# A change to a kernel

A Trainium2 kernel in raw Bass. Each change is traced through the code before it is run; then its result is given, and at the end why.

## The inputs

The reference program's inputs, by name, type and shape:

~~~text
x: float32 [64, 256, 256]
ctx_1024: float32 [64, 120, 256]
mask_Bx1xS2_bk0: bool [64, 1, 120]
L0_xattn_W_out: float32 [256, 256]
L0_xattn_scale: float32 []
L0_xattn_log_C: float32 []
L0_ffn_cn_w1: float32 [256, 256]
L0_ffn_cn_b1: float32 [256]
L0_ffn_cn_w2: float32 [256, 128]
L0_ffn_cn_b2: float32 [128]
L0_ffn_cn_w3: float32 [128, 64]
L0_ffn_cn_b3: float32 [64]
L0_ffn_cn_w4: float32 [64, 1]
L0_ffn_cn_b4: float32 [1]
L0_ffn_gc_w1: float32 [256, 128]
L0_ffn_gc_b1: float32 [128]
L0_ffn_gc_w2: float32 [128, 64]
L0_ffn_gc_b2: float32 [64]
L0_ffn_gc_w3: float32 [64, 1]
L0_ffn_gc_b3: float32 [1]
L0_ffn_adaptive_range: float32 [1]
~~~

## The kernel

This version passes the check below. Parts that the changes do not touch are left out, as marked.

~~~python
from contextlib import ExitStack
import concourse.bass as bass
from concourse import mybir
ALU = mybir.AluOpType
ACT = mybir.ActivationFunctionType
AX = mybir.AxisListType
F32 = mybir.dt.float32
F16 = mybir.dt.float16
U8 = mybir.dt.uint8
P = 128
EPS = 1e-5
MASKED = -1e30
EXP_ROOM = 64.0
F_SCALE = 256.0
W_SCALE = 256.0
TINY = 1e-30
CT_LEAST = 1e-18
def xattn_ffn_kernel(nc, x, ctx, mask, W_out, scale, log_C,
                     cn_w1, cn_b1, cn_w2, cn_b2, cn_w3, cn_b3, cn_w4, cn_b4,
                     gc_w1, gc_b1, gc_w2, gc_b2, gc_w3, gc_b3, adaptive_range, out):
    NB, S, E = x.shape
    KEYS = ctx.shape[1]
    H, DH = 16, 16
    TT = S // P
    EK = E // P
    HALF = H // 2
    GROUPS4 = 4
    ROWS = 2 * DH
    HG = 4
    NG = H // HG
    SLOT = 2 * DH
    M2, M3 = cn_w2.shape[1], cn_w3.shape[1]
    G1, G2 = gc_w1.shape[1], gc_w2.shape[1]
    GROUP = 8
    CB = 2
    CT = CB * S
    CHUNKS = GROUP // CB
    CYCLES = 3
    PASSES = CYCLES * CHUNKS
    UPDATES = (CYCLES - 1) * CHUNKS
    LAG = 3
    XR = 16
    NLOAD = 4
    QR = 4
    VR = 4
    BANK = 512
    NGROUPS = NB // GROUP
    with ExitStack() as stack:
        def sb(name, shape, dt=F32):
            return stack.enter_context(nc.sbuf_tensor(name, shape, dt))
        def sem(name):
            return stack.enter_context(nc.semaphore(name))
# ... lines 53 to 103 left out
        SQ = 32
        QB = S // SQ
# ... lines 106 to 117 left out
        h2 = sb("h2", [P, 2, CT])
        h3 = sb("h3", [P, 2, S])
        coup = sb("coup", [P, 2, CT])
        move_u = sb("move_u", [P, EK, CT])
# ... lines 122 to 134 left out
        GT = TT * GROUP
        tok_th = sb("tok_th", [P, GT])
        tok_c = sb("tok_c", [P, CYCLES, GT])
        c12 = sb("c12", [P, GT])
        co_a2 = sb("co_a2", [P, GT])
        co_b2 = sb("co_b2", [P, GT])
        c3b2 = sb("c3b2", [P, GT])
        c3a2 = sb("c3a2", [P, GT])
        co_a3 = sb("co_a3", [P, GT])
        co_b3 = sb("co_b3", [P, GT])
        a3_r = sb("a3_r", [P, GT])
        b3_r = sb("b3_r", [P, GT])
        x_fac = sb("x_fac", [P, GT])
        x_add = sb("x_add", [P, GT])
        twisted = sb("twisted", [P, 2, TT, E])
        ps = stack.enter_context(nc.psum_tensor("ps", [P, 8, BANK], F32))
        ps_flat = ps[:].rearrange("p b n -> p (b n)")
        SCORE_BANK = 0
        PV_BANK = 4
        SIDE_BANK = 5
        TR_BANK = 6
        X_BANK = 7
        U_BANKS, V_BANKS = (0, 1), (2, 3)
        L2_BANKS = (4, 5)
        L3_BANK = TR_BANK
        SMALL_AT = S
        TOKEN_AT = S + 32
        L4_BANK = X_BANK
        L4_PAIR = (0, 1)
        def banks(first, n=1):
            return ps_flat[:, first * BANK:(first + n) * BANK]
        s_w = sem("s_w")
        s_mask = sem("s_mask")
        s_scal = sem("s_scal")
        s_ldx = [sem(f"s_ldx{n}") for n in range(NLOAD)]
        s_ldc = [sem(f"s_ldc{n}") for n in range(NLOAD)]
        s_st = [sem(f"s_st{n}") for n in range(XR)]
        s_pool0, s_vec0, s_act0, s_pe0 = sem("s_pool0"), sem("s_vec0"), sem("s_act0"), sem("s_pe0")
        s_va = [sem(f"s_va{n}") for n in range(VR)]
        s_stats = sem("s_stats")
        s_mv = sem("s_mv")
        s_var, s_var2 = sem("s_var"), sem("s_var2")
# ... lines 177 to 200 left out
        s_l2, s_h2 = sem("s_l2"), sem("s_h2")
        s_l3, s_h3 = sem("s_l3"), sem("s_h3")
        s_l4, s_th = sem("s_l4"), sem("s_th")
        s_ct = sem("s_ct")
        s_mvu, s_upd = sem("s_mvu"), sem("s_upd")
        s_mvv, s_vupd = sem("s_mvv"), sem("s_vupd")
        s_ztok = sem("s_ztok")
        s_ttok = sem("s_ttok")
        s_row = [sem(f"s_row{n}") for n in range(2)]
        s_coef = sem("s_coef")
# ... lines 211 to 216 left out
        COEFS = 16
        HIGH_AT = (2, 4)
        LOW_FIRST = {4: (0, 1)}
        LOW_LAST = {2: (0, 0), 4: (1, 0), 7: (1, 1)}
        SIDE_PRODUCTS = {4: (0, 0, 4), 5: (0, 4, 6), 6: (1, 0, 4), 7: (1, 4, 6)}
        SIDE_OUT = {5: 0, 7: 1}
        END_TW_DVE, END_TW_POOL = (0, 2, 4), (1, 3, 5, 6, 7)
        N_PARITY, N_MASK, N_BIAS, N_MAX, N_WO, N_ROW, N_SPREAD, N_SPLIT = 2, 3, 6, 11, 17, 18, 19, 28
        block = stack.enter_context(nc.Block())
        def col(ap):
            return ap.rearrange("(p a) -> p a", a=1)
# ... lines 228 to 246 left out
        def slots():
            for i in range(-2, NB + LAG):
                yield "attention", i
                done = i - LAG
                if done >= 0 and (done + 1) % GROUP == 0:
                    yield "ffn", done // GROUP
        def end_source(n, t):
            return xy[:, (NB - GROUP + n) % XR, t * E:(t + 1) * E]
        def end_twisted(n, t):
            return v_t[:].rearrange("p k (b e) -> p (k b) e", e=TT * E)[:, n, t * E:(t + 1) * E]
        def end_x(n, t):
            return f_t[:].rearrange("p k (b e) -> p (k b) e", e=TT * E)[:, n, t * E:(t + 1) * E]
        def after_ffn(i):
            return i >= GROUP + LAG and (i - LAG) % GROUP == 0
        def ahead_in_slot(i):
            if i < GROUP + LAG:
                return i + 2 if i >= 0 else None
            at = (i - LAG) % GROUP
            return None if at in (0, 1, 4) else i + 3 if at < 4 else i + 2
        def ahead_in_ffn(g):
            early = g * GROUP + GROUP + LAG
            return [b for b in range(early + 2, early + 5) if b < NB]
        def groups_before(i):
            return (i - LAG) // GROUP
        def uv_done(g, chunk):
            return 2 * EK * ((CHUNKS - 1) * g + chunk)
        def place(i):
            return (i - LAG) % GROUP if i >= LAG else None
        def paired(p):
            return p >= CHUNKS - 1
        def slot_of(p):
            return p // CHUNKS, p % CHUNKS
        @block.sync
        def _(eng):
            def load(b):
                if b >= XR:
                    eng.wait_ge(s_st[b % XR], 16 * (b // XR))
                if b >= NLOAD:
                    eng.wait_ge(s_stats, 2 * (b - NLOAD + 1))
                eng.dma_start(xy[:, b % XR, :], x[b].rearrange("(p t) e -> p (t e)", t=TT)) \
                   .then_inc(s_ldx[b % NLOAD], 16)
                if b >= NLOAD:
                    eng.wait_ge(s_ktr, b - NLOAD + 1)
                eng.dma_start(cbuf[:, b % NLOAD, :], ctx[b]).then_inc(s_ldc[b % NLOAD], 16)
            def load_values(b):
                if b < VR:
                    eng.wait_ge(s_pool0, 7)
                else:
                    eng.wait_ge(s_pv, 2 * (b - VR + 1))
                eng.dma_start(va[:, b % VR, :, 0:DH], ctx[b].rearrange("k (h d) -> k h d", d=DH)) \
                   .then_inc(s_va[b % VR], 16)
            def store(b):
                eng.wait_ge(s_res, 2 * (b + 1))
                eng.dma_start(out[b].rearrange("(p t) e -> p (t e)", t=TT), xy[:, b % XR, :]) \
                   .then_inc(s_st[b % XR], 16)
            def coupling_rows(g):
                if g:
                    eng.wait_ge(s_coef, COEFS * g)
                for p in range(UPDATES):
                    (cyc, chunk), turn = slot_of(p), UPDATES * g + p
                    eng.wait_ge(s_th, turn + 1)
                    for b in range(CB):
                        for t in range(TT):
# ... lines 310 to 342 left out
        def _(eng):
# ... lines 344 to 354 left out
            def query_scale(b):
                at = b % QR
                eng.wait_ge(s_mv, 2 * (b + 1))
                eng.tensor_scalar(var1[:, at, :], mv1[:, at, :, 1], EPS, None, ALU.add).then_inc(s_var, 1)
                eng.tensor_scalar(neg1[:, at, :], mv1[:, at, :, 0], -1.0, None, ALU.mult).then_inc(s_neg1, 1)
                eng.wait_ge(s_var, b + 1)
                eng.tensor_tensor(rstd1[:, at, :], var1[:, at, :], minus_half[:], ALU.pow).then_inc(s_rstd, 1)
            def query_hat(b):
                at = b % QR
                if b >= QR:
                    eng.wait_ge(s_qtr, b - QR + 1)
                eng.wait_ge(s_rstd, b + 1)
                eng.wait_ge(s_neg1, b + 1)
                for t in range(TT):
                    eng.tensor_scalar(q_hat[:, at, t, :], xy[:, b % XR, t * E:(t + 1) * E],
                                      neg1[:, at, t:t + 1], rstd1[:, at, t:t + 1],
                                      ALU.add, ALU.mult).then_inc(s_qhat, 1)
            def norm_2_scale(b):
                at = b % XR
                eng.wait_ge(s_mv2, 2 * (b + 1))
                eng.tensor_scalar(var2[:, b % 2, :], mv2[:, b % 2, :, 1], EPS, None, ALU.add).then_inc(s_var2, 1)
                eng.tensor_scalar(neg2[:, at, :], mv2[:, b % 2, :, 0], -1.0, None, ALU.mult).then_inc(s_neg2, 1)
                eng.wait_ge(s_var2, b + 1)
                eng.tensor_tensor(rstd2[:, at, :], var2[:, b % 2, :], minus_half[:], ALU.pow).then_inc(s_rstd2, 1)
            def norm_2(b):
                at = b % XR
                eng.wait_ge(s_neg2, b + 1)
                if b:
                    eng.wait_ge(s_ftr, b)
                eng.wait_ge(s_rstd2, b + 1)
                for t in range(TT):
                    eng.tensor_scalar(f_hat[:, t, :], xy[:, at, t * E:(t + 1) * E],
                                      neg2[:, at, t:t + 1], rstd2[:, at, t:t + 1],
                                      ALU.add, ALU.mult).then_inc(s_fhat, 1)
            def coefficients(g):
                done = COEFS * g
                for parity_row in s_row:
                    eng.wait_ge(parity_row, 16 * CB * TT * (UPDATES // 2) * (g + 1))
                eng.wait_ge(s_gcs, g + 1)
                eng.wait_ge(s_tw, TT * GROUP * g)
                eng.wait_ge(s_fac, TT * GROUP * g)
                first = g * GROUP % XR
                def step(needs, out, *args, scalar=False):
                    nonlocal count
                    eng.wait_ge(s_coef, done + needs)
                    (eng.tensor_scalar if scalar else eng.tensor_tensor)(out, *args).then_inc(s_coef, 1)
                    count += 1
# ... lines 402 to 406 left out
                def tb(buf):
                    return buf[:].rearrange("p (t b) -> p t b", b=GROUP)
# ... lines 409 to 418 left out
                step(6, tb(co_a3), tb(co_a2), deviation, ALU.mult)
                eng.wait_ge(s_ttok, g + 1)
                step(0, c3, tok_th[:], c_tok[:, 0:1], 1.0, ALU.mult, ALU.mult, scalar=True)
                step(9, last_c, last_c, by_batch, ALU.add)
# ... lines 423 to 429 left out
            def twisted_part(b):
                if b >= 2:
                    eng.wait_ge(s_res, 2 * (b - 1))
                eng.wait_ge(s_coef, COEFS * (b // GROUP + 1))
                for t in range(TT):
                    one = t * GROUP + b % GROUP
                    eng.tensor_scalar(twisted[:, b % 2, t, :], xy[:, b % XR, t * E:(t + 1) * E],
                                      neg2[:, b % XR, t:t + 1], b3_r[:, one:one + 1],
                                      ALU.add, ALU.mult).then_inc(s_tw, 1)
            def x_part(b):
                for t in range(TT):
                    one = t * GROUP + b % GROUP
                    eng.wait_ge(s_tw, TT * b + t + 1)
                    eng.tensor_scalar(xy[:, b % XR, t * E:(t + 1) * E], xy[:, b % XR, t * E:(t + 1) * E],
                                      x_fac[:, one:one + 1], x_add[:, one:one + 1],
                                      ALU.mult, ALU.add).then_inc(s_fac, 1)
            def low_half(g, chunk, k):
                number = CHUNKS * g + chunk
                eng.wait_ge(s_fhi, number + 1)
                tok, slot = slice(chunk * CT, (chunk + 1) * CT), number % 2
                eng.tensor_tensor(f_hl[:, slot, 1, k], f_t[:, k, tok], f_hl[:, slot, 0, k], ALU.subtract) \
                   .then_inc(s_flo, 1)
# ... lines 452 to 489 left out
            eng.wait_ge(s_coef, COEFS * NGROUPS)
            eng.wait_ge(s_upd, EK * UPDATES * NGROUPS)
            eng.wait_ge(s_h1, EK * PASSES * NGROUPS)
            for n in END_TW_POOL:
                for t in range(TT):
# ... lines 495 to 499 left out
        def _(eng):
# ... lines 501 to 507 left out
            def attention_constants():
                eng.wait_ge(s_scal, 32)
                eng.tensor_scalar(u_scale[:], scal[:, 0:1], 1.0 / DH ** 0.5, None, ALU.mult) \
                   .then_inc(s_vec0, 1)
                eng.wait_ge(s_act0, 1)
                eng.tensor_scalar(shift[:], clip[:], -EXP_ROOM, 0.0, ALU.add, ALU.max).then_inc(s_vec0, 1)
                eng.wait_ge(s_pe0, 1)
                eng.wait_ge(s_vec0, 5)
                eng.tensor_scalar(exp_bias[:], banks(TR_BANK)[0:KEYS, 0:NB], MASKED, shift[0:KEYS, 0:1],
                                  ALU.mult, ALU.subtract).then_inc(s_vec0, 1)
            def weight_constants():
# ... lines 519 to 531 left out
                eng.wait_ge(s_pe0, 2)
                eng.tensor_copy(wo_t[:].rearrange("p k e -> p (k e)"), banks(X_BANK)).then_inc(s_vec0, 1)
            def coupling_constants():
                eng.wait_ge(s_vec0, N_WO)
                eng.tensor_scalar(ct_square[:], c_tok[:], c_tok[:, 0:1], None, ALU.mult).then_inc(s_ct, 1)
                eng.wait_ge(s_ct, 1)
                eng.tensor_scalar(ct_least[:], ct_square[:], CT_LEAST ** 2, 2 * CT_LEAST, ALU.is_lt, ALU.mult).then_inc(s_ct, 1)
                eng.wait_ge(s_ct, 2)
                eng.tensor_tensor(ct_safe[:], c_tok[:], ct_least[:], ALU.add).then_inc(s_ct, 1)
                eng.wait_ge(s_ct, 3)
                eng.tensor_scalar(ct_neg[:], ct_safe[:], -1.0, None, ALU.mult).then_inc(s_ct, 1)
                eng.reciprocal(ct_inv[:], ct_safe[:]).then_inc(s_ct, 1)
            def largest_weight():
                eng.wait_ge(s_pe0, 3)
                eng.tensor_reduce(w_row[:], banks(X_BANK)[0:1, 0:P], AX.X, ALU.max).then_inc(s_vec0, 1)
            def split_weights():
                eng.wait_ge(s_pe0, 4)
                eng.tensor_scalar(w_max[:], banks(X_BANK)[:, 0:1], TINY, None, ALU.max).then_inc(s_vec0, 1)
                eng.wait_ge(s_vec0, N_SPREAD)
                eng.reciprocal(w_inv[:], w_max[:]).then_inc(s_vec0, 1)
# ... lines 552 to 564 left out
            def stats(b):
                eng.wait_ge(s_ldx[b % NLOAD], 16 * (b // NLOAD + 1))
                if b:
                    eng.wait_ge(s_mv, 2 * b)
                for t in range(TT):
                    eng.bn_stats(stats1[:, t, :], xy[:, b % XR, t * E:(t + 1) * E]).then_inc(s_stats, 1)
                if b >= QR:
                    eng.wait_ge(s_qhat, 2 * (b - QR + 1))
                for t in range(TT):
                    eng.wait_ge(s_stats, 2 * b + t + 1)
                    eng.bn_aggr(mv1[:, b % QR, t, :], stats1[:, t, :]).then_inc(s_mv, 1)
            def queries_out(b):
                eng.wait_ge(s_qtr, b + 1)
                if b >= 2:
                    eng.wait_ge(s_score, 2 * (b - 1))
                eng.tensor_copy(q_t[:, b % 2].rearrange("p k q -> p (k q)"), banks(TR_BANK)).then_inc(s_qt, 1)
            def keys_out(b):
                eng.wait_ge(s_ktr, b + 1)
                eng.tensor_tensor(k_t[:, b % 2].rearrange("p o k n -> p o (k n)"),
                                  banks(TR_BANK)[:, 0:EK * KEYS].unsqueeze(1).to_broadcast([P, 2, EK * KEYS]),
                                  parity[:].unsqueeze(2).to_broadcast([P, 2, EK * KEYS]), ALU.mult).then_inc(s_kt, 1)
            def attn_out(b, n):
                eng.wait_ge(s_pv, 2 * b + n + 1)
                if b >= 2:
                    eng.wait_ge(s_on, b - 1)
                eng.transpose(o_t[:, b % 2, 2 * n:2 * n + 2].rearrange("p c q r -> p (c q r)"),
                              banks(PV_BANK)).then_inc(s_ot, 1)
            def divide(b):
                eng.wait_ge(s_ot, 2 * (b + 1))
                if b:
                    eng.wait_ge(s_on, b)
                eng.reciprocal(inv_sum[:], o_t[:, b % 2, :, :, DH]).then_inc(s_inv, 1)
                if b:
                    eng.wait_ge(s_oft, b)
                eng.wait_ge(s_inv, b + 1)
                eng.tensor_tensor(o_n[:].rearrange("p q k a d -> p (k a) q d"), o_t[:, b % 2, :, :, 0:DH],
                                  inv_sum[:].unsqueeze(3).to_broadcast([P, NG, QB, DH]), ALU.mult).then_inc(s_on, 1)
            def attn_features(b):
                eng.wait_ge(s_on, b + 1)
                if b:
                    eng.wait_ge(s_proj, TT * b)
                eng.transpose(of_t[:].rearrange("p k (q i) -> p q k i", i=SQ),
                              o_n[:].rearrange("p q k a d -> p q k (a d)")).then_inc(s_oft, 1)
            def residual(b):
                eng.wait_ge(s_proj, TT * (b + 1))
                eng.tensor_tensor(xy[:, b % XR, :], xy[:, b % XR, :], banks(X_BANK), ALU.add).then_inc(s_y, 1)
            def stats_2(b):
                eng.wait_ge(s_y, b + 1)
# ... lines 613 to 622 left out
            def high_half(g, chunk):
                number = CHUNKS * g + chunk
                eng.wait_ge(s_ft, 2 * (g * GROUP + (chunk + 1) * CB))
                if number >= 2:
                    eng.wait_ge(s_ul1, EK * (number - 1))
                eng.tensor_copy(f_hl[:, number % 2, 0], f_t[:, :, chunk * CT:(chunk + 1) * CT]).then_inc(s_fhi, 1)
            def side_out(g, m):
                eng.wait_ge(s_vec0, N_SPLIT)
                eng.wait_ge(s_sl1, EK * g + m + 1)
                if g:
                    eng.wait_ge(s_vupd, EK * (CHUNKS * (g - 1) + 1))
                    eng.wait_ge(s_mvu, EK * (UPDATES * (g - 1) + CHUNKS + 1))
                eng.tensor_scalar(v_t[:, m, 0:CT], banks(SIDE_BANK), uv_scale[:, 0:1], None, ALU.mult).then_inc(s_side, 1)
            def straight_first_out(g, m):
                eng.wait_ge(s_flo, EK * (CHUNKS * g + 1))
                eng.wait_ge(s_ul1, EK * CHUNKS * g + m + 1)
                eng.tensor_scalar(f_t[:, m, 0:CT], banks(U_BANKS[m]), uv_scale[:, 0:1], None, ALU.mult).then_inc(s_u0, 1)
            def shifted(turn, chunk, b, other):
                tok = slice((chunk * CB + b) * S, (chunk * CB + b + 1) * S)
                return (coup[:, turn % 2, b * S:(b + 1) * S].unsqueeze(1).to_broadcast([P, EK, S]),
                        r_batch[:, chunk * CB + b:chunk * CB + b + 1], other[:, :, tok], ALU.add, ALU.mult)
            def update_both(g, p):
                chunk = slot_of(p)[1]
                turn, number = UPDATES * g + p, CHUNKS * g + chunk
                tok = slice(chunk * CT, (chunk + 1) * CT)
                eng.wait_ge(s_th, turn + 1)
                eng.wait_ge(s_ratio, g + 1)
                if chunk == 0:
# ... lines 651 to 656 left out
                for b in range(CB):
                    eng.scalar_tensor_tensor(move_u[:, :, b * S:(b + 1) * S], *shifted(turn, chunk, b, v_t)).then_inc(s_mvu, 1)
                for b in range(CB):
                    eng.scalar_tensor_tensor(move_v[:, :, b * S:(b + 1) * S], *shifted(turn, chunk, b, f_t)).then_inc(s_mvv, 1)
                eng.wait_ge(s_mvu, CB * (turn + 1))
                eng.wait_ge(s_mvv, CB * (number + 1))
                for m in range(EK):
                    eng.scalar_tensor_tensor(f_t[:, m, tok], move_u[:, m, :], ct_safe[:, 0:1], f_t[:, m, tok],
# ... lines 665 to 668 left out
            def update_u(g, p):
                chunk = slot_of(p)[1]
                turn, number = UPDATES * g + p, CHUNKS * g + chunk
                tok = slice(chunk * CT, (chunk + 1) * CT)
                eng.wait_ge(s_th, turn + 1)
                eng.wait_ge(s_vupd, EK * (number + 1))
                eng.wait_ge(s_h1, EK * (PASSES * g + p + 1))
                eng.wait_ge(s_upd, EK * turn)
                for b in range(CB):
                    eng.scalar_tensor_tensor(move_u[:, :, b * S:(b + 1) * S], *shifted(turn, chunk, b, v_t)).then_inc(s_mvu, 1)
                eng.wait_ge(s_mvu, CB * (turn + 1))
                for m in range(EK):
                    eng.scalar_tensor_tensor(f_t[:, m, tok], move_u[:, m, :], ct_safe[:, 0:1], f_t[:, m, tok],
                                             ALU.mult, ALU.add).then_inc(s_upd, 1)
            def combine(b):
                eng.wait_ge(s_fac, TT * (b + 1))
                eng.wait_ge(s_tw, TT * (b + 1))
                q = E // 4
                y = xy[:, b % XR, :].rearrange("p (t a q) -> p t a q", t=TT, q=q)
                other = twisted[:, b % 2].rearrange("p t (a q) -> p t a q", q=q)
                eng.tensor_tensor(y[:, :, 0:4:3, :], y[:, :, 0:4:3, :], other[:, :, 2:0:-1, :], ALU.add).then_inc(s_res, 1)
                eng.tensor_tensor(y[:, :, 1:3, :], y[:, :, 1:3, :], other[:, :, 3::-3, :], ALU.subtract).then_inc(s_res, 1)
# ... lines 691 to 699 left out
                other = v_t[:].rearrange("p k (b t a q) -> p (k b) t a q", t=TT, a=4, q=q)[:, n]
                eng.tensor_tensor(y[:, :, 0:4:3, :], x_part[:, :, 0:4:3, :], other[:, :, 2:0:-1, :], ALU.add) \
                   .then_inc(s_res, 1)
                eng.tensor_tensor(y[:, :, 1:3, :], x_part[:, :, 1:3, :], other[:, :, 3::-3, :], ALU.subtract) \
                   .then_inc(s_res, 1)
            late = []
            for kind, i in slots():
                if i == 2 and kind == "attention":
                    split_weights()
                if kind == "attention":
                    new, nxt, here, old = ahead_in_slot(i), i + 1, i - 1, i - 2
                    if i == -2:
                        stats(0)
                        attention_constants()
                        stats(1)
                    if 0 <= here < NB:
                        attn_out(here, 0)
                    if 0 <= nxt < NB:
                        queries_out(nxt)
                    if new is not None and 2 <= new < NB:
                        stats(new)
                    if not after_ffn(i):
                        for b in late[:1]:
                            combine(b)
                    if place(i) in HIGH_AT:
                        high_half((i - LAG) // GROUP, HIGH_AT.index(place(i)))
                    if 0 <= nxt < NB:
                        keys_out(nxt)
                    if place(i) in SIDE_OUT:
                        side_out((i - LAG) // GROUP, SIDE_OUT[place(i)])
                    if 0 <= here < NB:
                        attn_out(here, 1)
                        divide(here)
                        attn_features(here)
                    if 0 <= old < NB:
                        residual(old)
                        stats_2(old)
                    if after_ffn(i):
                        for b in late[:1]:
                            combine(b)
# ... lines 740 to 745 left out
                else:
# ... lines 747 to 758 left out
                    for p in range(CHUNKS):
                        update_both(i, p)
                    for p in range(CHUNKS, UPDATES):
                        update_u(i, p)
                    late = list(range(i * GROUP, (i + 1) * GROUP))
            eng.wait_ge(s_coef, COEFS * NGROUPS)
            eng.wait_ge(s_mvu, EK * UPDATES * NGROUPS)
            for n in range(GROUP):
                if n in END_TW_DVE:
# ... lines 768 to 776 left out
        def _(eng):
            eng.wait_ge(s_scal, 32)
            eng.activation(clip[:], scal[:, 1:2], ACT.Exp).then_inc(s_act0, 1)
            def tanh(b, n):
                eng.wait_ge(s_score, 2 * b + n + 1)
                if b >= 2:
                    eng.wait_ge(s_pv, 2 * (b - 2) + n + 1)
                eng.activation(probs[:, b % 2, n * HALF:(n + 1) * HALF, :].rearrange("k h q -> k (h q)"),
                               banks(SCORE_BANK, 4)[0:KEYS, :], ACT.Tanh, scale=u_scale[0:KEYS, 0:1]).then_inc(s_tanh, 1)
            def exp(b, n):
                eng.wait_ge(s_tanh, 2 * b + n + 1)
                p = probs[:, b % 2, n * HALF:(n + 1) * HALF, :].rearrange("k h q -> k (h q)")
                eng.activation(p, p, ACT.Exp, scale=clip[0:KEYS, 0:1], bias=exp_bias[:, b:b + 1]).then_inc(s_exp, 1)
            def features(b):
                eng.wait_ge(s_ftr, b + 1)
                if b >= GROUP:
                    g, chunk = b // GROUP, b % GROUP // CB
                    eng.wait_ge(s_h1, EK * (PASSES * (g - 1) + (CYCLES - 1) * CHUNKS + chunk + 1))
                    eng.wait_ge(s_glob, 3 * g)
                at = b % GROUP
                for k in range(EK):
                    eng.activation(f_t[:, k, at * S:(at + 1) * S], banks(TR_BANK)[:, k * S:(k + 1) * S],
                                   ACT.Identity, scale=F_SCALE, accum_out=f_sum[:, k, at:at + 1]).then_inc(s_ft, 1)
            def gelu1(g, p, halves=range(EK)):
                (cyc, chunk), n = slot_of(p), PASSES * g + p
                if n >= 2:
                    eng.wait_ge(s_l2, n - 1)
                for m in halves:
                    if cyc == 0 and chunk == 0:
                        eng.wait_ge(s_w, n_weights)
                        eng.wait_ge(s_u0, EK * g + m + 1)
# ... lines 808 to 811 left out
                    else:
                        eng.wait_ge(s_upd, EK * (UPDATES * g + p - CHUNKS) + m + 1)
                        source, by = f_t[:, m, chunk * CT:(chunk + 1) * CT], 1.0
                    eng.activation(h1[:, p % 2, m, :], source, ACT.Gelu, bias=b1[:, m:m + 1], scale=by) \
                       .then_inc(s_h1, 1)
            def twisted_out(g, chunk, m):
                tok = slice(chunk * CT, (chunk + 1) * CT)
                eng.wait_ge(s_vec0, N_SPLIT)
                if g:
                    eng.wait_ge(s_upd, EK * (UPDATES * (g - 1) + CHUNKS + chunk + 1))
                eng.wait_ge(s_vl1, EK * ((CHUNKS - 1) * g + chunk - 1) + m + 1)
                eng.activation(v_t[:, m, tok], banks(V_BANKS[m]), ACT.Identity, scale=uv_scale[:, 0:1]).then_inc(s_uv, 1)
            def straight_out(g, chunk, m):
                tok = slice(chunk * CT, (chunk + 1) * CT)
                eng.wait_ge(s_flo, EK * (CHUNKS * g + chunk + 1))
                eng.wait_ge(s_ul1, EK * (CHUNKS * g + chunk) + m + 1)
                eng.activation(f_t[:, m, tok], banks(U_BANKS[m]), ACT.Identity, scale=uv_scale[:, 0:1]).then_inc(s_uv, 1)
            def gelu2(g, p):
                n = PASSES * g + p
                eng.wait_ge(s_l2, n + 1)
                if n >= 2:
                    eng.wait_ge(s_l3, n - 1)
                eng.activation(h2[:, p % 2, :], banks(L2_BANKS[p % 2]), ACT.Gelu, bias=b2[:, 0:1]).then_inc(s_h2, 1)
            def gelu3(g, p):
                n = PASSES * g + p
                eng.wait_ge(s_l3, n + 1)
                if p < 2:
                    if g:
                        eng.wait_ge(s_ztok, CHUNKS * g)
                elif p - 2 < UPDATES:
                    eng.wait_ge(s_l4, UPDATES * g + p - 1)
                else:
                    eng.wait_ge(s_ztok, CHUNKS * g + p - 1 - UPDATES)
                eng.activation(h3[:, p % 2, :], banks(L3_BANK)[:, 0:S], ACT.Gelu, bias=b3[:, 0:1]).then_inc(s_h3, 1)
            def tanh4(g, p):
                turn = UPDATES * g + p
                eng.wait_ge(s_l4, turn + 1)
                if turn >= 2:
                    eng.wait_ge(s_mvu, EK * (turn - 1))
                    eng.wait_ge(s_row[turn % 2], 16 * CB * TT * (turn // 2))
                    before, cyc_before = (turn - 2) // UPDATES, (turn - 2) % UPDATES // CHUNKS
                    if cyc_before == 0:
                        eng.wait_ge(s_mvv, EK * (CHUNKS * before + (turn - 2) % UPDATES + 1))
                source = ps[:, L4_PAIR[0]:L4_PAIR[1] + 1, 0:S] if paired(p) else ps[:, L4_BANK, :].rearrange("p (b s) -> p b s", b=CB)
                eng.activation(coup[:, turn % 2, :].rearrange("p (b s) -> p b s", b=CB), source, ACT.Tanh, scale=0.5,
                               bias=half_b4[:, 0:1]).then_inc(s_th, 1)
            def token_tanh(g):
                eng.wait_ge(s_ztok, CHUNKS * (g + 1))
                eng.wait_ge(s_coef, COEFS * g)
                eng.activation(tok_th[:], banks(TR_BANK)[:, TOKEN_AT:TOKEN_AT + GT], ACT.Tanh, scale=0.5,
                               bias=half_b4[:, 0:1]).then_inc(s_ttok, 1)
            eng.wait_ge(s_vec0, N_BIAS)
            for kind, i in slots():
                if kind == "attention":
                    first = i >= GROUP + LAG and (i - LAG) % GROUP == 0
                    last = i >= LAG and (i - LAG + 1) % GROUP == 0
                    if 0 <= i < NB and not first:
                        tanh(i, 0)
                    if 0 <= i - 1 < NB and not first:
                        exp(i - 1, 1)
                    if 0 <= i < NB and not first:
                        tanh(i, 1)
                    if 0 <= i < NB:
                        exp(i, 0)
                    if 0 <= i - LAG < NB:
                        features(i - LAG)
                    if last and i < NB:
                        exp(i, 1)
                else:
                    early = i * GROUP + GROUP + LAG
                    glob = banks(TR_BANK)[:, SMALL_AT:SMALL_AT + 3 * GROUP]
                    eng.wait_ge(s_glob, 3 * i + 1)
                    eng.activation(gh1[:], glob[:, 0:GROUP], ACT.Gelu, bias=gb1[:, 0:1], scale=1.0 / (S * F_SCALE)) \
                       .then_inc(s_gact, 1)
                    gelu1(i, 0)
                    eng.wait_ge(s_glob, 3 * i + 2)
                    eng.activation(gh2[0:G2, :], glob[0:G2, GROUP:2 * GROUP], ACT.Gelu, bias=gb2[0:G2, 0:1]) \
                       .then_inc(s_gact, 1)
                    twisted_out(i, 1, 0)
                    twisted_out(i, 1, 1)
# ... lines 892 to 894 left out
                    eng.wait_ge(s_gcs, i)
                    eng.activation(gth[:], glob[:, 2 * GROUP:3 * GROUP], ACT.Tanh, scale=0.5,
                                   bias=half_gb3[:, 0:1]).then_inc(s_gact, 1)
                    gelu1(i, 1, [1])
# ... lines 899 to 924 left out
                    gelu2(i, 4)
                    gelu1(i, 5, [1])
                    for p in range(CHUNKS + 1, PASSES + 1):
                        if p - 2 < UPDATES:
                            tanh4(i, p - 2)
                        if p <= UPDATES:
                            gelu3(i, p - 1)
                            gelu1(i, p + 1)
                            gelu2(i, p)
                        else:
                            if p + 1 < PASSES:
                                gelu1(i, p + 1)
                            if p < PASSES:
                                gelu2(i, p)
                            gelu3(i, p - 1)
                            if early < NB and p >= PASSES - 2 and p < PASSES:
                                tanh(early, p - PASSES + 2)
                    token_tanh(i)
            eng.wait_ge(s_coef, COEFS * NGROUPS)
            eng.wait_ge(s_upd, EK * UPDATES * NGROUPS)
            for n in range(GROUP):
                for t in range(TT):
                    one = t * GROUP + n
                    eng.activation(end_x(n, t), end_source(n, t), ACT.Identity, scale=x_fac[:, one:one + 1],
                                   bias=x_add[:, one:one + 1]).then_inc(s_end_x, 1)
        @block.tensor
        def _(eng):
            eng.wait_ge(s_pool0, 3)
            eng.wait_ge(s_vec0, N_MASK)
            eng.transpose(banks(TR_BANK)[0:KEYS, 0:NB], mask_f[:], ident[0:NB, 0:NB]).then_inc(s_pe0, 1)
            for _ in range(10):
                eng.matmul(banks(X_BANK)[:, 0:P], ident[:], ident[:], start=True, stop=True)
            def transpose_w_out():
                eng.wait_ge(s_w, n_weights)
                for k in range(EK):
                    for m in range(EK):
                        last = eng.transpose(banks(X_BANK)[:, k * E + m * P:k * E + (m + 1) * P],
                                             wo_in[:, m, k * P:(k + 1) * P], ident[:])
                last.then_inc(s_pe0, 1)
            def largest_beside():
                eng.wait_ge(s_vec0, N_MAX)
                eng.wait_ge(s_vec0, N_WO)
                eng.transpose(banks(X_BANK)[0:1, 0:P], w_max[:], ident[:]).then_inc(s_pe0, 1)
            def largest_spread():
                eng.wait_ge(s_pool0, 7)
                eng.wait_ge(s_vec0, N_ROW)
                eng.matmul(banks(X_BANK)[:, 0:1], ones[0:1, :], w_row[:], start=True, stop=True).then_inc(s_pe0, 1)
            def queries(b):
                eng.wait_ge(s_qhat, 2 * (b + 1))
                if b == 0:
                    eng.wait_ge(s_vec0, N_BIAS)
                elif after_ffn(b - 1):
                    eng.wait_ge(s_ttok, groups_before(b - 1))
                elif b >= LAG + 2:
                    eng.wait_ge(s_ft, 2 * (b - LAG - 1))
                else:
                    eng.wait_ge(s_kt, b)
                for k in range(EK):
                    for t in range(TT):
                        last = eng.transpose(banks(TR_BANK)[:, k * S + t * P:k * S + (t + 1) * P],
                                             q_hat[:, b % QR, t, k * P:(k + 1) * P], ident[:])
                last.then_inc(s_qtr, 1)
            def keys(b):
                eng.wait_ge(s_ldc[b % NLOAD], 16 * (b // NLOAD + 1))
                eng.wait_ge(s_qt, b + 1)
                for k in range(EK):
                    last = eng.transpose(banks(TR_BANK)[:, k * KEYS:(k + 1) * KEYS],
                                         cbuf[:, b % NLOAD, k * P:(k + 1) * P], ident[0:KEYS, 0:KEYS])
                last.then_inc(s_ktr, 1)
            def scores(b, n):
                eng.wait_ge(s_qt, b + 1)
                eng.wait_ge(s_kt, b + 1)
                if n == 0 and after_ffn(b):
                    eng.wait_ge(s_th, UPDATES * groups_before(b))
                    eng.wait_ge(s_uv, uv_done(groups_before(b), 0))
                elif 2 * b + n:
                    eng.wait_ge(s_tanh, 2 * b + n)
                for odd in range(2):
                    for r in range(GROUPS4):
                        rows = slice(r * ROWS, (r + 1) * ROWS)
                        last = eng.matmul(banks(SCORE_BANK + r)[0:KEYS, odd * S:(odd + 1) * S],
                                          k_t[rows, b % 2, odd, n, :], q_t[rows, b % 2, n, :],
                                          start=True, stop=True, tile_position=(r * ROWS, 0))
                last.then_inc(s_score, 1)
            def weighted_values(b, n):
                eng.wait_ge(s_exp, 2 * b + n + 1)
                eng.wait_ge(s_va[b % VR], 16 * (b // VR + 1))
                if after_ffn(b + 1) and n == 0:
                    eng.wait_ge(s_h2, PASSES * groups_before(b + 1) - 1)
                if 2 * b + n:
                    eng.wait_ge(s_ot, 2 * b + n)
                for c in (2 * n, 2 * n + 1):
                    for j in range(HG):
                        h = n * HALF + 2 * j + c % 2
                        last = eng.matmul(banks(PV_BANK)[j * SLOT:(j + 1) * SLOT, (c % 2) * S:(c % 2 + 1) * S],
                                          va[:, b % VR, h, :], probs[:, b % 2, h, :], start=True, stop=True,
                                          tile_position=(0, j * SLOT))
                last.then_inc(s_pv, 1)
            def project(b, t):
                eng.wait_ge(s_oft, b + 1)
                if t == 0:
                    if b == 0:
                        eng.wait_ge(s_vec0, N_SPREAD)
                    else:
                        eng.wait_ge(s_y, b)
                    if after_ffn(b + 2):
                        eng.wait_ge(s_th, UPDATES * groups_before(b + 2))
                for k in range(EK):
                    last = eng.matmul(banks(X_BANK)[:, t * E:(t + 1) * E], of_t[:, k, t * P:(t + 1) * P],
                                      wo_t[:, k, :], start=(k == 0), stop=(k == EK - 1))
                last.then_inc(s_proj, 1)
            def norm_to_features(b):
                eng.wait_ge(s_fhat, 2 * (b + 1))
                nxt = b + LAG + 1
                if nxt < NB:
                    eng.wait_ge(s_kt, nxt + 1)
                else:
                    eng.wait_ge(s_ft, 2 * b)
                for k in range(EK):
                    for t in range(TT):
                        last = eng.transpose(banks(TR_BANK)[:, k * S + t * P:k * S + (t + 1) * P],
                                             f_hat[:, t, k * P:(k + 1) * P], ident[:])
                last.then_inc(s_ftr, 1)
            PRODUCTS = [(w, f, k) for w, f in ((0, 0), (1, 0), (0, 1)) for k in range(EK)]
            def layer1_side(g, m, first, end):
                halves = f_hl[:, CHUNKS * g % 2]
                if first == 0 and m == 0:
                    eng.wait_ge(s_vec0, N_SPLIT)
                    eng.wait_ge(s_fhi, CHUNKS * g + 1)
                    if g:
                        eng.wait_ge(s_h2, PASSES * g)
                elif first == 0:
                    eng.wait_ge(s_side, EK * g + m)
                for n in range(first, end):
                    w, f, k = PRODUCTS[n]
                    if f == 1:
# ... lines 1061 to 1077 left out
            def layer1_straight(g, chunk, m):
# ... lines 1079 to 1084 left out
                else:
                    eng.wait_ge(s_h1, EK * (PASSES * g + chunk - 1) + m + 1)
                    eng.wait_ge(s_uv, uv_done(g, chunk - 2) + EK + m + 1)
                for n, (w, f, k) in enumerate(PRODUCTS):
# ... lines 1089 to 1091 left out
            def layer2(g, p):
                n = PASSES * g + p
                bank = L2_BANKS[p % 2]
                if p >= 2:
                    eng.wait_ge(s_h2, n - 1)
                else:
                    eng.wait_ge(s_ot, 2 * min(GROUP * g + GROUP + LAG - 1, NB))
                    eng.wait_ge(s_side, EK * (g + 1))
                for k in range(EK):
                    eng.wait_ge(s_h1, EK * n + k + 1)
                    last = eng.matmul(banks(bank), w2[:, k, :], h1[:, p % 2, k, :], start=(k == 0), stop=(k == EK - 1))
                last.then_inc(s_l2, 1)
            def layer3(g, p):
                n = PASSES * g + p
                eng.wait_ge(s_h2, n + 1)
                eng.wait_ge(s_h3, n)
                eng.wait_ge(s_gact, 3 * (g + 1))
                for b in range(CB):
                    last = eng.matmul(banks(L3_BANK)[b * M3:(b + 1) * M3, 0:S], w3[:],
                                      h2[:, p % 2, b * S:(b + 1) * S], start=True, stop=True,
                                      tile_position=(0, b * M3))
                last.then_inc(s_l3, 1)
            def layer4(g, p):
                turn = UPDATES * g + p
                eng.wait_ge(s_h3, PASSES * g + p + 1)
                if p == 0:
                    eng.wait_ge(s_y, min(GROUP * g + GROUP + LAG - 2, NB))
                else:
                    eng.wait_ge(s_th, turn)
                if paired(p):
                    eng.wait_ge(s_uv, uv_done(g, CHUNKS - 1))
                for b in range(CB):
                    rows = slice(b * M3, (b + 1) * M3)
                    if paired(p):
                        last = eng.matmul(banks(L4_PAIR[b])[:, 0:S], w4rep[rows, b, :], h3[rows, p % 2, :],
                                          start=True, stop=True, tile_position=(b * M3, 0))
                    else:
                        last = eng.matmul(banks(L4_BANK)[:, b * S:(b + 1) * S], w4rep[:, b, :], h3[:, p % 2, :],
                                          start=True, stop=True)
                last.then_inc(s_l4, 1)
            def token_output(g, p):
                chunk, n = slot_of(p)[1], PASSES * g + p
                eng.wait_ge(s_h3, n + 1)
                for t in range(TT):
                    at = TOKEN_AT + t * GROUP + chunk * CB
                    last = eng.matmul(banks(TR_BANK)[:, at:at + CB], h3[:, p % 2, t * P:(t + 1) * P],
                                      w4rep[:, :, 0], start=True, stop=True)
                last.then_inc(s_ztok, 1)
            def global_net(g, layer):
                dst = banks(TR_BANK)[:, SMALL_AT:SMALL_AT + 3 * GROUP]
                if layer == 0:
                    eng.wait_ge(s_ft, 2 * (g + 1) * GROUP)
                    for k in range(EK):
                        last = eng.matmul(dst[:, 0:GROUP], g1[:, k, :], f_sum[:, k, :], start=(k == 0), stop=(k == EK - 1))
                else:
                    eng.wait_ge(s_gact, 3 * g + layer)
                    if layer == 1:
                        last = eng.matmul(dst[0:G2, GROUP:2 * GROUP], g2[:], gh1[:], start=True, stop=True)
                    else:
                        last = eng.matmul(dst[:, 2 * GROUP:3 * GROUP], g3rep[0:G2, :], gh2[0:G2, :],
                                          start=True, stop=True)
                last.then_inc(s_glob, 1)
            early = None
            for kind, i in slots():
                if kind == "attention":
                    nxt, here, old = i + 1, i - 1, i - 2
                    if i == 2:
                        largest_spread()
                    if i != early:
                        if 0 <= i < NB:
                            scores(i, 0)
                        if 0 <= here < NB:
                            weighted_values(here, 0)
                        if 0 <= nxt < NB:
                            queries(nxt)
                        if place(i) in SIDE_PRODUCTS:
                            layer1_side((i - LAG) // GROUP, *SIDE_PRODUCTS[place(i)])
                        if 0 <= i < NB:
                            scores(i, 1)
                        if 0 <= old < NB:
                            project(old, 0)
                    else:
                        if old < NB:
                            project(old, 0)
                        if nxt < NB:
                            queries(nxt)
                        if here < NB:
                            weighted_values(here, 1)
                    if 0 <= nxt < NB:
                        keys(nxt)
                    if 0 <= here < NB and i != early:
                        weighted_values(here, 1)
                    if 0 <= old < NB:
                        project(old, 1)
                    if 0 <= i - LAG < NB:
                        norm_to_features(i - LAG)
                    if i == 0:
                        transpose_w_out()
                    if i == 1:
                        largest_beside()
                else:
                    early = i * GROUP + GROUP + LAG
                    layer1_straight(i, 0, 0)
                    layer1_straight(i, 0, 1)
                    global_net(i, 0)
                    layer1_twisted(i, 1, 0)
                    layer1_twisted(i, 1, 1)
                    global_net(i, 1)
                    layer1_straight(i, 1, 0)
                    layer2(i, 0)
                    global_net(i, 2)
                    layer1_straight(i, 1, 1)
# ... lines 1204 to 1212 left out
                    layer1_twisted(i, 3, 0)
                    layer2(i, 2)
                    layer1_twisted(i, 3, 1)
                    layer3(i, 2)
                    layer1_straight(i, 3, 0)
                    layer1_straight(i, 3, 1)
                    layer4(i, 2)
                    layer2(i, 3)
                    layer2(i, 4)
                    layer3(i, 3)
                    for p in range(CHUNKS + 1, PASSES + 2):
                        if p - 2 < UPDATES:
                            layer4(i, p - 2)
                        if UPDATES < p < PASSES:
                            layer2(i, p)
                        if p - 2 >= UPDATES:
                            token_output(i, p - 2)
                        if p - 1 < PASSES:
                            layer3(i, p - 1)
                        if p <= UPDATES:
                            layer2(i, p)
                        if early < NB:
                            if p == PASSES - 2:
                                scores(early, 0)
                            if p == PASSES - 1:
                                scores(early, 1)
                            if p == PASSES:
                                weighted_values(early - 1, 0)
_INS = ['x', 'ctx_1024', 'mask_Bx1xS2_bk0', 'L0_xattn_W_out', 'L0_xattn_scale', 'L0_xattn_log_C',
        'L0_ffn_cn_w1', 'L0_ffn_cn_b1', 'L0_ffn_cn_w2', 'L0_ffn_cn_b2', 'L0_ffn_cn_w3', 'L0_ffn_cn_b3',
        'L0_ffn_cn_w4', 'L0_ffn_cn_b4', 'L0_ffn_gc_w1', 'L0_ffn_gc_b1', 'L0_ffn_gc_w2', 'L0_ffn_gc_b2',
        'L0_ffn_gc_w3', 'L0_ffn_gc_b3', 'L0_ffn_adaptive_range']
def kernel(**inputs):
    import numpy as _np
    import concourse.bacc as _bacc
    from concourse import mybir as _mybir
    from concourse.bass_utils import run_bass_kernel_spmd as _run
    nc = _bacc.Bacc("TRN2", target_bir_lowering=False, num_devices=1)
    arrays, args = {}, []
    for name in _INS:
        a = _np.ascontiguousarray(inputs[name])
        a = a.reshape(a.shape or (1,))
        arrays[f"in_{name}_dram"] = a
        args.append(nc.dram_tensor(f"in_{name}_dram", a.shape, _mybir.dt.from_np(a.dtype), kind="ExternalInput").ap())
    shape = tuple(inputs['x'].shape)
    args.append(nc.dram_tensor("out_0_dram", shape, _mybir.dt.float32, kind="ExternalOutput").ap())
# ... lines 1259 to 1262 left out
~~~

## The check

Each version is built for the chip and then run in the instruction-level simulator with its race detector on. The run must end, and the outputs must be finite and agree with the reference within bounds. A version can fail by a data race, a semaphore race, a deadlock, NaN or inf, wrong values, a read of memory that it has not written, or a refusal by the build. The simulator fills memory that was never written with NaN and refuses most reads of bytes that still belong to an earlier tile.

## Change 1, to the kernel above

~~~diff
--- before.py
+++ after.py
@@ -712,9 +712,11 @@
                         stats(0)
                         attention_constants()
                         stats(1)
+                    if after_ffn(i) and nxt < NB:
+                        queries_out(nxt)
                     if 0 <= here < NB:
                         attn_out(here, 0)
-                    if 0 <= nxt < NB:
+                    if 0 <= nxt < NB and not after_ffn(i):
                         queries_out(nxt)
                     if new is not None and 2 <= new < NB:
                         stats(new)
@@ -873,6 +875,8 @@
                         tanh(i, 1)
                     if 0 <= i < NB:
                         exp(i, 0)
+                    if i < NB and first:
+                        tanh(i, 1)
                     if 0 <= i - LAG < NB:
                         features(i - LAG)
                     if last and i < NB:
@@ -937,8 +941,8 @@
                             if p < PASSES:
                                 gelu2(i, p)
                             gelu3(i, p - 1)
-                            if early < NB and p >= PASSES - 2 and p < PASSES:
-                                tanh(early, p - PASSES + 2)
+                            if early < NB and p == PASSES - 2:
+                                tanh(early, 0)
                     token_tanh(i)
             eng.wait_ge(s_coef, COEFS * NGROUPS)
             eng.wait_ge(s_upd, EK * UPDATES * NGROUPS)
@@ -1170,21 +1174,30 @@
                             scores(i, 1)
                         if 0 <= old < NB:
                             project(old, 0)
+                        if 0 <= nxt < NB:
+                            keys(nxt)
+                        if 0 <= here < NB:
+                            weighted_values(here, 1)
+                        if 0 <= old < NB:
+                            project(old, 1)
+                        if 0 <= i - LAG < NB:
+                            norm_to_features(i - LAG)
                     else:
-                        if old < NB:
-                            project(old, 0)
+                        if i < NB:
+                            scores(i, 1)
                         if nxt < NB:
                             queries(nxt)
                         if here < NB:
+                            weighted_values(here, 0)
+                        if nxt < NB:
+                            keys(nxt)
+                        if old < NB:
+                            project(old, 0)
+                        if here < NB:
                             weighted_values(here, 1)
-                    if 0 <= nxt < NB:
-                        keys(nxt)
-                    if 0 <= here < NB and i != early:
-                        weighted_values(here, 1)
-                    if 0 <= old < NB:
-                        project(old, 1)
-                    if 0 <= i - LAG < NB:
                         norm_to_features(i - LAG)
+                        if old < NB:
+                            project(old, 1)
                     if i == 0:
                         transpose_w_out()
                     if i == 1:
@@ -1225,19 +1238,16 @@
                             layer4(i, p - 2)
                         if UPDATES < p < PASSES:
                             layer2(i, p)
-                        if p - 2 >= UPDATES:
+                        if p - 2 >= UPDATES and p < PASSES:
                             token_output(i, p - 2)
                         if p - 1 < PASSES:
                             layer3(i, p - 1)
+                        if p >= PASSES:
+                            token_output(i, p - 2)
                         if p <= UPDATES:
                             layer2(i, p)
-                        if early < NB:
-                            if p == PASSES - 2:
-                                scores(early, 0)
-                            if p == PASSES - 1:
-                                scores(early, 1)
-                            if p == PASSES:
-                                weighted_values(early - 1, 0)
+                        if early < NB and p == PASSES - 2:
+                            scores(early, 0)
 _INS = ['x', 'ctx_1024', 'mask_Bx1xS2_bk0', 'L0_xattn_W_out', 'L0_xattn_scale', 'L0_xattn_log_C',
         'L0_ffn_cn_w1', 'L0_ffn_cn_b1', 'L0_ffn_cn_w2', 'L0_ffn_cn_b2', 'L0_ffn_cn_w3', 'L0_ffn_cn_b3',
         'L0_ffn_cn_w4', 'L0_ffn_cn_b4', 'L0_ffn_gc_w1', 'L0_ffn_gc_b1', 'L0_ffn_gc_w2', 'L0_ffn_gc_b2',
~~~

### Trace

1. The diff, in order.
 - DVE: in an `after_ffn(i)` slot, `queries_out(nxt)` moves ahead of `attn_out(here, 0)` (bank 6, `q_t`, `s_qt`).
 - ACT: `tanh(i, 1)` of the early slot moves from the FFN tail to after `exp(i, 0)`, before `features` (banks 0-3, `probs`, `s_tanh`).
 - ACT: the FFN tail keeps only `tanh(early, 0)`, at p = 10.
 - PE: the early slot becomes `scores(i,1)`, `queries`, `weighted_values(here,0)`, `keys`, `project(old,0)`, `weighted_values(here,1)`, `norm_to_features`, `project(old,1)`. The ordinary slot keeps its order.
 - PE: the FFN tail issues `token_output(i, p - 2)` after `layer3(i, p - 1)` once p >= 12 (bank 6, `s_ztok`, `s_l3`).
 - PE: only `scores(early, 0)` stays in the tail. No wait lines inside the helper functions change.

2. Constants: CHUNKS = 4, PASSES = 12, UPDATES = 8. FFN 0 follows attention slot 10, so early = 11; FFN 1 follows slot 18, so early = 19. Slots stop at NB + 2, so the early slot after the last group never occurs. The unguarded `norm_to_features(i - LAG)` therefore receives 8, 16 and so on, all in range.

3. DVE, slot 11. Can `queries_out(12)` now stand in front of something PE needs first? It waits for `s_qtr` >= 13 and `s_score` >= 22. PE issues `queries(12)` before `weighted_values(10,0)`, and `queries(12)` needs `s_qhat` >= 26 and `s_ttok` >= 1. `s_score` 22 is `scores(10,1)`, from slot 10. DVE then runs `attn_out(10,0)` on `s_pv` >= 21, and `keys_out(12)` on `s_ktr` >= 13. PE's `keys(12)` follows `weighted_values(10,0)` and needs only `s_qt` >= 13. The printed chain has no cycle.

4. Scores and tanh, early slot. `scores(11,0)` at p = 10 makes `s_score` 23, and `tanh(11,0)` makes `s_tanh` 23. `scores(11,1)` takes the branch `eng.wait_ge(s_tanh, 2 * b + n)` with value 23, so banks 0-3 have been read before they are overwritten. On ACT, `exp(11,0)` wants 23. Then `tanh(11,1)` wants `s_score` 24 and `s_pv` >= 20, both reachable, since `scores(11,1)` is PE's first work in the slot. `scores(12,0)` then wants `s_tanh` 24. `exp(11,1)` still runs in slot 12 through `exp(i - 1, 1)`. The counts match.

5. `weighted_values(10,0)` writes bank 4, the layer 2 bank for even passes. Its line `eng.wait_ge(s_h2, PASSES * groups_before(b + 1) - 1)` gives 11, so pass 10 has been read. Pass 11 uses bank 5. `weighted_values(10,1)` wants `s_ot` >= 21, and DVE reaches `attn_out(10,0)` ahead of `keys_out(12)`. Bank 4 is protected.

6. Bank 6 in the new early slot. `queries(12)` follows `s_ttok`, the token reader. `keys(12)` follows `s_qt` 13, and `norm_to_features(8)` follows `s_kt` 13. Each writer waits for the previous reader. `project(9,0)` and `project(9,1)` share bank 7; residual 9 waits for both, and the first waits for `s_y` >= 9 and `s_th` >= 8.

7. Could moving `norm_to_features(8)` before `project(9,1)` deadlock? It needs `s_fhat` >= 18 from GpSimd's `norm_2(8)`, whose inputs come from slot 10's `stats_2(8)`. If GpSimd waited on batch 9's second norm before `norm_2(8)`, a cycle would form through residual 9. GpSimd's slot sequence is left out, so this cannot be decided and carries no weight.

8. FFN tail, p = 10 and 11. At p = 10 the order is `layer2(10)`, `token_output(8)`, `layer3(9)`; at p = 11 it is `layer2(11)`, `token_output(9)`, `layer3(10)`. The token product is still queued before the next layer 3 there. `token_output(9)` waits for `s_h3` >= 10, so `gelu3(9)` has finished with bank 6. Nothing changed for these trips.

9. FFN tail, p = 12, group 0. Formerly `token_output(10)` came before `layer3(11)`. Now `layer3(11)` comes first. It waits for `s_h2` >= 12, `s_h3` >= 11 and `s_gact` >= 3, writes bank 6 columns 0:S, and increments `s_l3` to 12. Next `token_output(10)` waits only for `eng.wait_ge(s_h3, n + 1)`, that is 11, already met by `layer3(11)`'s own wait. Its two matmuls write bank 6 from TOKEN_AT = S + 32.

10. Who reads bank 6 then? ACT's `gelu3(0, 11)` runs `eng.wait_ge(s_l3, n + 1)` with 12, then, as p - 2 = 9 is not below 8, `eng.wait_ge(s_ztok, CHUNKS * g + p - 1 - UPDATES)`, which is 2. `s_ztok` is 1 after `token_output(8)` and 2 after `token_output(9)`; `token_output(10)` would make it 3. So ACT may read bank 6 as soon as `layer3(11)` completes, with the matmuls of `token_output(10)` still to be written.

11. Does another wait order the two? `token_output(10)` does not wait for `s_h3` 12, and `gelu3(11)` does not wait for `s_ztok` 3. In-order matmul completion orders `token_output(10)` after `layer3(11)`, which is the wrong side: it places the write after the increment that releases the reader. In the old order that same PE property put `token_output(10)` before `s_l3` 12, and so before `gelu3(11)`. The swap removed that edge.

12. Are separate columns enough? The token columns lie beyond 0:S, so no bytes overlap. The Trainium skill's page on PSUM says that a TensorE write and a ScalarE read of one bank and quadrant at once collide even at disjoint columns, and must be guarded by bank. The token matmul covers all 128 partitions, since its stationary operand `h3[..., t * P:(t + 1) * P]` has 128 columns, so it shares every quadrant `gelu3` reads. The kernel follows the same discipline: `layer3` waits for `s_gact` >= 3(g+1), although it consumes nothing of the global net's; only the bank is shared.

13. p = 13: no layer 3 remains. `token_output(11)` waits for `s_h3` >= 12, so `gelu3(11)` has finished. `token_tanh` waits for `s_ztok` >= 4. Only the pair at p = 12 is exposed, once in every group. The `h3` slots are not at fault: pass 10 reads slot 0 while `gelu3(11)` writes slot 1.

14. Weighing: the reordered attention slot holds on the printed lines. The swapped tail leaves `token_output(g, 10)` writing bank 6 unordered with `gelu3(g, 11)` reading it, first met in FFN 0. The missing edge is certain; whether the accesses meet in one cycle depends on timing, but an ordering check by bank should report it. No value need go wrong and no wait is unsatisfied in the printed chain. The forecast is a PSUM bank conflict, reported as a data race.

Verdict before the run: it fails with a data race (chance of passing: 14 in 100).

### Result

The version failed with a data race.

~~~text
PsumBankConflict: PSUM bank conflict (core 0): Activation READ(ps) and the earlier PE WRITE(ps) both use PSUM bank 6, partitions 0-31, and nothing orders them: the earlier instruction is PE instruction #671 and engine Activation is only synchronized with PE instructions through #669.
Prior Instruction I-10901 :  PE Matmult out=[dt.float32@ps_set+3372:[[4096, 128], [1, 2]]] in=[dt.float32@w4rep_set:[[256, 128], [128, 2]], dt.float32@h3_set+128:[[512, 128], [1, 128]]] start_tensor_calc=True stop_tensor_calc=True tile_size=(128, 128) tile_position=(0, 0)  update:S[s_ztok]++1
Current Instruction I-7460 : ACT Activation wait:S[s_ztok]>=2 out=[dt.float32@h3_set+256:[[512, 128], [1, 256]]] in=[dt.float32@ps_set+3072:[[4096, 128], [1, 256]], dt.float32@b3_set:[[1, 128], [1, 1]], 1, 0] func=ActivationFunctionType.Gelu  update:S[s_h3]++1
~~~

## Trying a fix

Steps 9 to 11 found this. PE #671 writes ps column 3372, which is 3072 + TOKEN_AT + 8 + 4: `token_output(0, 10)`, t = 1. The Activation is `gelu3(0, 11)`, waiting for `s_ztok` 2. It must wait for 3, which keeps the new PE order.

~~~diff
--- before.py
+++ after.py
@@ -844,5 +844,5 @@
                     eng.wait_ge(s_l4, UPDATES * g + p - 1)
                 else:
-                    eng.wait_ge(s_ztok, CHUNKS * g + p - 1 - UPDATES)
+                    eng.wait_ge(s_ztok, CHUNKS * g + p - 1 - UPDATES + (p == PASSES - 1))
                 eng.activation(h3[:, p % 2, :], banks(L3_BANK)[:, 0:S], ACT.Gelu, bias=b3[:, 0:1]).then_inc(s_h3, 1)
             def tanh4(g, p):
~~~

For pass 11 the wait becomes `CHUNKS * g + 3`, so both matmuls of `token_output(g, 10)` finish before ACT reads bank 6. That product needs only `s_h3` 11 of group 0, which `gelu3(0, 10)` supplies, so no cycle arises. `token_output(g, 11)` still follows `gelu3(g, 11)`. The main risk is a fault the first one hid: `norm_to_features(8)` before `project(9, 1)` may deadlock through GpSimd's left-out slot order. A pass is likelier than not. Chance of passing: 76 in 100.

The patched version passed the check.

The run confirms that the wait for 3 closes the race and that no second fault shows in the simulator; the patched version was not run on a chip. The patch cures the fault. It keeps the new PE order; the overlap of `gelu3(g, 11)` with `token_output(g, 10)` that it rules out is the race itself, and the kernel before the change did not allow it either. "It must wait for 3" is too strong: restoring the PE order at p = 12 would also order the pair. The forecast's deadlock doubt was a guess at left-out GpSimd lines.

## Why change 1 failed

The rule, from the message and the Trainium skill's PSUM page: two engines on one bank and quadrant need an order even at disjoint columns. Before the change, PE order put this token write ahead of the `layer3` increment that releases the reader. A chip would be harmed if the accesses overlap (not run): the page gives an error status and wrong read data.

The trace in hindsight. The forecast was right, and by the real cause. Steps 9 to 11 decided it, and step 12 rightly held that separate columns do not help.

Two steps are false as written. Step 3 says `keys(12)` "needs only `s_qt` >= 13"; it also waits for `s_ldc[0]` >= 64, a DMA count that changes nothing in the finding. Step 8's "Nothing changed for these trips" holds only for the order of the token products and layer 3: `scores(early, 1)` and `tanh(early, 1)` left the trip p = 11, as step 1 records.

Step 7 rested on left-out GpSimd lines and rightly carried no weight. The patched version keeps that slot order and ends in the simulator, which settles its deadlock doubt there. The failure itself comes in FFN 0, before slot 11.

To carry over. When two PE writes to one PSUM bank swap places, check whether the write that now comes second had been ordered before a reader of the same bank and quadrant only by standing ahead of the matmul whose increment releases that reader, even if the columns are disjoint.
